# A change to a kernel

A Trainium2 kernel in raw Bass. Each change is traced through the code before it is run; then its result is given, and at the end why.

## The inputs

From the reference program:

~~~python
kernel_name = 'mk_flamingo_gated_d4_seqx_r8_c67b0b'
~~~

The reference program's inputs, by name, type and shape:

~~~text
x: float32 [64, 64, 128]
ctx_1024: float32 [64, 64, 128]
g_xattn: float32 [4]
g_ffn: float32 [4]
L0_xattn_w_q: float32 [128, 128]
L0_xattn_w_k: float32 [128, 128]
L0_xattn_w_v: float32 [128, 128]
L0_ffn_w1: float32 [512, 128]
L0_ffn_conv_w: float32 [512, 1, 3]
L0_ffn_conv_b: float32 [512]
L0_ffn_w2: float32 [128, 512]
L1_xattn_Wq: float32 [128, 16, 64]
L1_xattn_Wk: float32 [128, 16, 64]
L1_xattn_Wv: float32 [128, 16, 64]
L1_xattn_Wo: float32 [16, 64, 128]
L1_ffn_gate_w: float32 [8, 128]
L1_ffn_w_gate: float32 [8, 64, 128]
L1_ffn_w_up: float32 [8, 64, 128]
L1_ffn_w_down: float32 [8, 128, 64]
L2_xattn_Wq: float32 [128, 128]
L2_xattn_bq: float32 [128]
L2_xattn_Wk: float32 [128, 128]
L2_xattn_bk: float32 [128]
L2_xattn_Wv: float32 [128, 128]
L2_xattn_bv: float32 [128]
L2_xattn_Wo: float32 [128, 128]
L2_xattn_bo: float32 [128]
L2_ffn_W_r: float32 [128, 128]
L2_ffn_W_k: float32 [128, 128]
L2_ffn_W_v: float32 [128, 128]
L2_ffn_mu_r: float32 [128]
L2_ffn_mu_k: float32 [128]
L3_xattn_Wq: float32 [128, 128]
L3_xattn_Wk: float32 [128, 128]
L3_xattn_Wv: float32 [128, 128]
L3_xattn_Wo: float32 [128, 128]
L3_ffn_W1: float32 [512, 128]
L3_ffn_b1: float32 [512]
L3_ffn_W2: float32 [128, 512]
L3_ffn_b2: float32 [128]
L3_ffn_scale: float32 []
~~~

## The kernel

This version passes the check below. Parts that the changes do not touch are left out, as marked.

~~~python
from contextlib import ExitStack
import numpy as np
import concourse.bass as bass
from concourse import mybir
F32 = mybir.dt.float32
BF16 = mybir.dt.bfloat16
ALU = mybir.AluOpType
ACT = mybir.ActivationFunctionType
AX = mybir.AxisListType
P = 128
SEQ = 64
NB = P // SEQ
NT = 32
SLOTS = 4
UNROLL = SLOTS
NH = 16
PAIRS = NH // 2
HID = 512
# ... lines 19 to 21 left out
MAGIC = 12582912.0
def live(s, lag):
    return not isinstance(s, int) or 0 <= s - lag < NT
def exists(t):
    return not isinstance(t, int) or t >= 0
# ... lines 27 to 47 left out
class Stream:
# ... lines 49 to 54 left out
        self.xh = self.two("xh", [P, P])
# ... lines 56 to 72 left out
        self.xh_done = self.sem("xh_done")
        self.xtr_done = self.sem("xtr_done")
        self.xT_done = self.sem("xT_done")
        self.o_done = self.sem("o_done")
        self.res_done = self.sem("res_done")
# ... lines 78 to 81 left out
    def sb(self, n, shape, dt=F32):
        return self.c.enter_context(self.nc.sbuf_tensor(f"{self.name}_{n}", shape, dt))
# ... lines 84 to 130 left out
    def bn_first(self, dve, t, n):
        dve.wait_ge(self.x_loaded[n // 2], moved(t, n))
        self.nc.vector.bn_stats(self.bn[n % 2][:, :], self.xin[:, n, :]).then_inc(self.bn_done, 1)
    def bn_second(self, dve, t, p):
        dve.wait_ge(self.bn_done, t + 1)
        dve.sem_inc(self.bn_waited, 1)
        self.nc.vector.bn_aggr(self.mv[p][:, :], self.bn[p][:, :]).then_inc(self.mv_done, 1)
    def bn_third(self, dve, t, p):
        dve.wait_ge(self.mv_done, t + 1)
        if exists(t - 2):
            dve.wait_ge(self.rstd_done, t - 1)
        self.nc.vector.tensor_scalar_add(self.var[p][:, :], self.mv[p][:, 1:2], EPS).then_inc(self.var_done, 1)
    def ln_pow(self, pool, t, p, minus_half):
        pool.wait_ge(self.var_done, t + 1)
        if exists(t - 2):
            pool.wait_ge(self.xh_done, t - 1)
        self.nc.gpsimd.tensor_tensor(self.rstd[p][:, :], self.var[p][:, :], minus_half[:, :],
                                     ALU.pow).then_inc(self.rstd_done, 1)
    def ln_norm(self, dve, t, n):
        p = n % 2
        dve.wait_ge(self.rstd_done, t + 1)
        if exists(t - 2):
            dve.wait_ge(self.xtr_done, t - 1)
        self.nc.vector.tensor_scalar(self.xh[p][:, :], self.xin[:, n, :], self.mv[p][:, 0:1],
                                     self.rstd[p][:, :], ALU.subtract, ALU.mult).then_inc(self.xh_done, 1)
    def x_transpose(self, pe, t, p, psX, ident, ready=None, src=None):
# ... lines 157 to 160 left out
    def x_copy(self, act, t, p, psX, used, per):
        act.wait_ge(self.xtr_done, t + 1)
        if exists(t - 2):
            act.wait_ge(used, per * (t - 1))
        self.nc.scalar.copy(self.xT[p][:, :], psX[:, 0:P]).then_inc(self.xT_done, 1)
    def add_residual(self, dve, t, n, psO, coef):
        dve.wait_ge(self.o_done, t + 1)
        dve.wait_ge(self.res_loaded[n // 2], moved(t, n))
        if exists(t - SLOTS):
            dve.wait_ge(self.stored[n // 2], moved(t - SLOTS, n))
        self.nc.vector.scalar_tensor_tensor(self.xout[:, n, :], psO[:, 0:P], coef, self.xres[:, n, :],
                                            ALU.mult, ALU.add).then_inc(self.res_done, 1)
def prepare(nc, c, w):
    def sb(name, shape, dt=F32):
        return c.enter_context(nc.sbuf_tensor(name, shape, dt))
# ... lines 176 to 205 left out
    WJ = sb("WJ", [P, 3, HID])
# ... lines 207 to 209 left out
    minus_half = sb("minus_half", [P, 1])
    coef2 = sb("coef2", [P, 1])
    mu = {n: sb("l2f_" + n, [P, P]) for n in ("wr0", "wr1", "wk0", "wk1")}
    keep.update(tg=tg, A0=A0, AT=AT, B=B, WJ=WJ, tern2=tern2, bias3=bias3, ones_bf=ones_bf,
                minus_half=minus_half, coef2=coef2, half_gate=half_gate, **mu)
    with ExitStack() as pc:
        def tmp(name, shape, dt=F32):
            return pc.enter_context(nc.sbuf_tensor(name, shape, dt))
# ... lines 218 to 241 left out
        with nc.Block() as block:
# ... lines 243 to 268 left out
            def _(dve):
# ... lines 270 to 279 left out
                for i, wx in enumerate((w1T, w2T)):
                    nc.vector.tensor_reduce(asum[:, i:i + 1], wx[:, :, :], AX.XY, ALU.add,
                                            apply_absolute_value=True).then_inc(sums_ready, 1)
# ... lines 283 to 316 left out
def load_gate(k, i):
    return k["tg"][:, i:i + 1]
def layer0_attention(nc, k, src, dst, ctx):
    LAG = 5
    with ExitStack() as c:
        S = Stream(nc, c, "a0", src, dst, ctx)
        qT, V, E, PT = (S.two(n, [P, P]) for n in ("qT", "V", "E", "PT"))
        nmax, ssum, rinv, coef = (S.two(n, [P, 1]) for n in ("nmax", "ssum", "rinv", "coef"))
        psX, psQ, psV, psS, psPT, psO = (S.bank(n) for n in ("psX", "psQ", "psV", "psS", "psPT", "psO"))
# ... lines 326 to 329 left out
        S.ctx_used = s_done, 1
# ... lines 331 to 342 left out
        def _(pe):
# ... lines 344 to 348 left out
            def project_v(t, n):
                pe.wait_ge(S.ctx_loaded[n // 2], moved(t, n))
                if exists(t - 1):
                    pe.wait_ge(v_copied, t)
                nc.tensor.matmul(psV[:, 0:P], S.ctxT[:, n, :], k["l0_wv"][:, :], start=True, stop=True)\
                    .then_inc(v_done, 1)
# ... lines 355 to 360 left out
            def transpose_p(t, p):
                pe.wait_ge(exp_done, t + 1)
# ... lines 363 to 365 left out
            def values(t, p):
                pe.wait_ge(pt_copied, t + 1)
                pe.wait_ge(v_copied, t + 1)
                if exists(t - 1):
                    pe.wait_ge(S.res_done, t)
                nc.tensor.matmul(psO[:, 0:P], PT[p][:, :], V[p][:, :], start=True, stop=True).then_inc(S.o_done, 1)
            def step(s, n):
                q = n % 2
                if live(s, 4):
                    scores(s - 4, n)
                if live(s, 5):
# ... lines 377 to 388 stand in the diff
            def step(s, n):
                q = n % 2
                if live(s, 5):
                    t, p = s - 5, 1 - q
                    act.wait_ge(ptr_done, t + 1)
                    if exists(t - 2):
                        act.wait_ge(S.o_done, t - 1)
                    nc.scalar.copy(PT[p][:, :], psPT[:, 0:P]).then_inc(pt_copied, 1)
                if live(s, 3):
                    t, p = s - 3, 1 - q
                    act.wait_ge(q_done, t + 1)
# ... lines 400 to 407 stand in the diff
                    if exists(t - 2):
                        act.wait_ge(rinv_done, t - 1)
                    nc.scalar.activation(E[p][:, :], E[p][:, :], ACT.Exp, bias=nmax[p][:, :],
                                         accum_out=ssum[p][:, :]).then_inc(exp_done, 1)
                if live(s, 3):
                    t, p = s - 3, 1 - q
                    act.wait_ge(v_done, t + 1)
# ... lines 415 to 439 stand in the diff
                    if exists(t - 2):
                        dve.wait_ge(ptr_done, t - 1)
                    nc.vector.tensor_tensor(E[p][:, :], psS[:, 0:P], k["causal"][:, :], ALU.add).then_inc(masked, 1)
                if live(s, 1):
                    S.bn_first(dve, s - 1, (n - 1) % SLOTS)
                if live(s, 4):
                    t, p = s - 4, q
                    dve.wait_ge(masked, t + 1)
                    if exists(t - 2):
                        dve.wait_ge(exp_done, t - 1)
                    nc.vector.tensor_reduce(nmax[p][:, :], E[p][:, :], AX.X, ALU.max, negate=True)\
                        .then_inc(max_done, 1)
# ... lines 452 to 461 stand in the diff
    LAG = 6
    with ExitStack() as c:
        S = Stream(nc, c, "f0", src, dst)
        xpad = S.two("xpad", [P, NB, PADDED])
        xq, xd = S.two("xq", [P, P]), S.two("xd", [P, P])
        amax, step1, inv1, amax2, step2, inv2, coef = (
            S.two(n, [P, 1]) for n in ("amax", "step1", "inv1", "amax2", "step2", "inv2", "coef"))
        th, g, gm = (S.two(n, [P, HID]) for n in ("th", "g", "gm"))
        q2 = S.two("q2", [P, HID], BF16)
        q2T = S.two("q2T", [P, HID], BF16)
        magic = S.sb("magic", [P, 1])
        identb = S.sb("identb", [P, P], BF16)
        psX, psO = S.bank("psX"), S.bank("psO")
        psH = [S.bank(f"psH{i}") for i in range(2)]
        psT = S.bank("psT", BF16)
        xT_used = S.sem("xT_used")
        ready, amax_done, step_done, inv_done, round_done, xd_done, h_done, th_done, g_done, amax2_done, \
            step2_done, inv2_done, gm_done, q2_done, coef_done, qtr_done, qT_done = (S.sem(n) for n in (
                "ready", "amax_done", "step_done", "inv_done", "round_done", "xd_done", "h_done", "th_done",
                "g_done", "amax2_done", "step2_done", "inv2_done", "gm_done", "q2_done", "coef_done",
                "qtr_done", "qT_done"))
# ... lines 483 to 487 left out
        def _(pool):
            nc.gpsimd.tensor_copy(identb[:, :], k["ident"][:, :]).then_inc(ready, 1)
            nc.gpsimd.memset(magic[:, :], MAGIC).then_inc(ready, 1)
            for p in range(2):
                nc.gpsimd.memset(xpad[p][:, :, :], 0.0).then_inc(ready, 1)
            def step(s, n):
                q = n % 2
                if live(s, 1):
                    S.ln_pow(pool, s - 1, 1 - q, k["minus_half"])
# ... lines 497 to 511 stand in the diff
                last.then_inc(h_done, 1)
            def transpose_q(t, p):
                pe.wait_ge(q2_done, t + 1)
                if exists(t - 1):
                    pe.wait_ge(qT_done, t)
                for i in range(CH):
                    last = nc.tensor.transpose(psT[:, i * P:(i + 1) * P], q2[p][:, i * P:(i + 1) * P], identb[:, :])
                last.then_inc(qtr_done, 1)
            def down(t, p):
                pe.wait_ge(qT_done, t + 1)
                if exists(t - 1):
                    pe.wait_ge(S.res_done, t)
                for i in range(CH):
                    last = nc.tensor.matmul(psO[:, 0:P], q2T[p][:, i * P:(i + 1) * P], k["tern2"][:, i, :],
                                            start=(i == 0), stop=(i == CH - 1))
                last.then_inc(S.o_done, 1)
# ... lines 528 to 547 stand in the diff
                    if exists(t - 2):
                        act.wait_ge(q2_done, t - 1)
                    nc.scalar.activation(gm[p][:, :], g[p][:, :], ACT.Identity, bias=magic[:, :],
                                         scale=inv2[p][:, :]).then_inc(gm_done, 1)
                if live(s, 3):
                    t, p = s - 3, 1 - q
                    act.wait_ge(h_done, t + 1)
# ... lines 555 to 573 stand in the diff
            def step(s, n):
# ... lines 575 to 580 stand in the diff
                    if exists(t - 2):
# ... lines 582 to 635 stand in the diff
                    nc.vector.tensor_scalar_mul(coef[ph][:, :], step2[ph][:, :], k["coef2"][:, :])\
                        .then_inc(coef_done, 1)
            run_steps(dve, step, LAG)
def softmax_max_sub(dve, nc, nmax, E, psS, t, p, s_done, max_done, sub_done, e_used):
    for hf in range(2):
        dve.wait_ge(s_done, 2 * t + hf + 1)
        if hf == 0:
            if exists(t - 2):
                dve.wait_ge(sub_done, 2 * t - 2)
        nc.vector.tensor_reduce(nmax[p][:, 8 * hf:8 * hf + 8], psS[hf][:, :].rearrange("p (h k) -> p h k", k=SEQ),
                                AX.X, ALU.max).then_inc(max_done, 1)
    for hf in range(2):
# ... lines 648 to 651 left out
        nc.vector.tensor_tensor(E[p][:, hf, :].rearrange("p (h k) -> p h k", k=SEQ),
                                psS[hf][:, :].rearrange("p (h k) -> p h k", k=SEQ),
                                nmax[p][:, 8 * hf:8 * hf + 8].unsqueeze(2).broadcast_to([P, 8, SEQ]),
                                ALU.subtract).then_inc(sub_done, 1)
def layer1_attention(nc, k, src, dst, ctx):
    LAG = 4
    with ExitStack() as c:
        S = Stream(nc, c, "a1", src, dst, ctx)
# ... lines 660 to 663 left out
        rmax, ssum, rinv = (S.two(n, [P, NH]) for n in ("rmax", "ssum", "rinv"))
        psM = [S.bank(f"psM{i}") for i in range(2)]
        psS = [S.bank(f"psS{i}") for i in range(2)]
        psT = [S.bank(f"psT{i}") for i in range(2)]
        psX, psO = S.bank("psX"), S.bank("psO")
# ... lines 669 to 672 left out
        S.ctx_used = proj_done, 8
# ... lines 674 to 693 left out
        def _(pe):
# ... lines 695 to 724 left out
            def values(t, p):
                for hf in range(2):
                    pe.wait_ge(p_done, 2 * t + hf + 1)
                    if exists(t - 1):
                        pe.wait_ge(pt_copied, 2 * t + hf - 1)
                    for i in range(4):
                        last = nc.tensor.transpose(psT[hf][:, i * P:(i + 1) * P], E[p][:, hf, i * P:(i + 1) * P],
                                                   k["ident"][:, :])
                    last.then_inc(ptr_done, 1)
                if exists(t - 1):
                    pe.wait_ge(S.res_done, t)
                for i in range(PAIRS):
                    if i % 4 == 0:
                        pe.wait_ge(pt_copied, 2 * t + i // 4 + 1)
                    for b in range(NB):
                        last = nc.tensor.matmul(psO[64 * b:64 * b + 64, 0:P], PT[p][:, i, 64 * b:64 * b + 64],
                                                U[p][:, b, i, :], start=(i == 0), stop=(i == PAIRS - 1))
                last.then_inc(S.o_done, 1)
# ... lines 743 to 789 left out
        def _(dve):
            def step(s, n):
# ... lines 792 to 798 left out
                if live(s, 3):
                    softmax_max_sub(dve, nc, rmax, E, psS, s - 3, 1 - q, s_done, max_done, sub_done, ptr_done)
                    t, p = s - 3, 1 - q
                    for hf in range(2):
# ... lines 803 to 813 left out
                        nc.vector.reciprocal(rinv[p][:, h8], ssum[p][:, h8]).then_inc(rinv_done, 1)
# ... lines 815 to 817 left out
def layer1_ffn(nc, k, src, dst):
    LAG = 7
    with ExitStack() as c:
        S = Stream(nc, c, "f1", src, dst)
        top, topw, th_top, rwh, coef = (S.two(n, [P, 1]) for n in ("top", "topw", "th_top", "rwh", "coef"))
        ranks, pick = (S.two(n, [P, NE]) for n in ("ranks", "pick"))
        TH, A, Hd = (S.two(n, [P, HID]) for n in ("TH", "A", "Hd"))
        HT = S.two("HT", [P, HID])
        gate2 = S.sb("gate2", [P, 1])
        psX, psL, psT, psO = (S.bank(n) for n in ("psX", "psL", "psT", "psO"))
        psG = [S.bank(f"psG{i}") for i in range(2)]
        psU = [S.bank(f"psU{i}") for i in range(2)]
        ready, l_done, g_done, u_done, top_done, ranks_done, topw_done, pick_done, thtop_done, rwh_done, \
            TH_done, A_done, H_done, picked, coef_done, htr_done, hT_done = (S.sem(n) for n in (
                "ready", "l_done", "g_done", "u_done", "top_done", "ranks_done", "topw_done", "pick_done",
                "thtop_done", "rwh_done", "TH_done", "A_done", "H_done", "picked", "coef_done", "htr_done",
# ... lines 834 to 837 left out
            S.sp_program(sp, LAG)
        @block.gpsimd
# ... lines 840 to 847 stand in the diff
                    pool.wait_ge(pick_done, t + 1)
# ... lines 849 to 854 stand in the diff
            def up(t, p):
                pe.wait_ge(S.xT_done, t + 1)
                if exists(t - 2):
                    pe.wait_ge(A_done, t - 1)
                nc.tensor.matmul(psG[p][:, :], S.xT[p][:, :], k["l1_wgT"][:, :], start=True, stop=True)\
                    .then_inc(g_done, 1)
# ... lines 861 to 875 left out
            def down(t, p):
                pe.wait_ge(hT_done, t + 1)
                if exists(t - 1):
                    pe.wait_ge(S.res_done, t)
# ... lines 880 to 895 left out
        def _(act):
            def step(s, n):
                q = n % 2
                if live(s, 6):
                    t, p = s - 6, q
                    act.wait_ge(htr_done, t + 1)
                    if exists(t - 2):
                        act.wait_ge(S.o_done, t - 1)
                    nc.scalar.copy(HT[p][:, :], psT[:, :]).then_inc(hT_done, 1)
                if live(s, 2):
                    S.x_copy(act, s - 2, q, psX, l_done, 1)
                if live(s, 4):
# ... lines 908 to 913 left out
                    act.wait_ge(g_done, t + 1)
# ... lines 915 to 919 left out
        def _(dve):
            nc.vector.tensor_scalar_mul(gate2[:, :], load_gate(k, 5), 2.0).then_inc(ready, 1)
            dve.wait_ge(ready, 1)
            def step(s, n):
# ... lines 924 to 929 stand in the diff
                        dve.wait_ge(H_done, t5 - 1)
                    nc.vector.scalar_tensor_tensor(A[p5][:, :], TH[p5][:, :], 1.0, psG[p5][:, :], ALU.add, ALU.mult)\
                        .then_inc(A_done, 1)
                if live(s, 4):
# ... lines 934 to 938 left out
                    nc.vector.tensor_reduce(top[p4][:, :], psL[:, 0:NE], AX.X, ALU.max).then_inc(top_done, 1)
                if live(s, 5):
# ... lines 941 to 944 left out
                    nc.vector.tensor_tensor(Hd[p5][:, :], psU[p5][:, :], A[p5][:, :], ALU.mult).then_inc(H_done, 1)
                if live(s, 4):
# ... lines 947 to 954 stand in the diff
                        dve.wait_ge(TH_done, t4 - 1)
                    if exists(t4 - 2):
                        dve.wait_ge(coef_done, t4 - 1)
                    nc.vector.tensor_scalar(rwh[p4][:, :], th_top[p4][:, :], 1.0, 0.25, ALU.add, ALU.mult)\
                        .then_inc(rwh_done, 1)
                    dve.wait_ge(ranks_done, t4 + 1)
                    nc.vector.tensor_reduce(topw[p4][:, :], ranks[p4][:, :], AX.X, ALU.max).then_inc(topw_done, 1)
                if live(s, 1):
                    S.bn_first(dve, s - 1, (n - 1) % SLOTS)
# ... lines 964 to 971 left out
                if live(s, 7):
                    dve.wait_ge(coef_done, s - 6)
# ... lines 974 to 976 left out
                if live(s, 5):
                    dve.wait_ge(rwh_done, t5 + 1)
                    if exists(t5 - 2):
                        dve.wait_ge(S.res_done, t5 - 1)
                    nc.vector.tensor_scalar(coef[p5][:, :], rwh[p5][:, :], rwh[p5][:, :], gate2[:, :],
                                            ALU.mult, ALU.mult).then_inc(coef_done, 1)
            run_steps(dve, step, LAG)
def small_head_attention(nc, k, name, src, dst, ctx, w, rotary, gate):
    LAG = 7
    G = NH // 4
    with ExitStack() as c:
        S = Stream(nc, c, name, src, dst, ctx)
# ... lines 989 to 995 left out
        rmax, rinv = S.two("rmax", [P, NH]), S.two("rinv", [P, NH])
        if rotary:
            rc, rs = S.two("rc", [P, 2, P]), S.two("rs", [P, 2, P])
        psX, psQK, psV, psO = S.bank("psX"), S.bank("psQK"), S.bank("psV"), S.bank("psO")
        psS = [S.bank(f"psS{i}") for i in range(2)]
        psT = [S.bank(f"psT{i}") for i in range(2)]
        o9 = psO[:, P:P + 9 * NH].rearrange("p (h e) -> p h e", e=9)
        ready, qk_done, qk_ready, qj_ready, kg_ready, v_done, v_copied, rc_done, rs_done, s_done, max_done, \
            sub_done, exp_done, ptr_done, pt_copied, pv_done, rinv_done, on_done, otr_done, oT_done = (
# ... lines 1005 to 1008 left out
        S.ctx_used = v_done, 1
# ... lines 1010 to 1038 left out
        def _(pe):
# ... lines 1040 to 1055 left out
            def project_v(t, n):
                if exists(t - 1):
                    pe.wait_ge(v_copied, t)
                for b in range(NB):
                    for j in range(2):
                        last = nc.tensor.matmul(psV[64 * j:64 * j + 64, b * P:(b + 1) * P],
                                                S.ctxT[:, n, 64 * b:64 * b + 64], k[w + "wvT2"][:, j, :],
                                                start=True, stop=True)
                last.then_inc(v_done, 1)
# ... lines 1065 to 1086 left out
            def values(t, p):
                pe.wait_ge(v_copied, t + 1)
                if exists(t - 1):
                    pe.wait_ge(on_done, t)
                if exists(t - 2):
                    pe.wait_ge(S.res_done, t - 1)
                for hf in range(2):
                    pe.wait_ge(pt_copied, 2 * t + hf + 1)
                    for g in range(G):
                        h = 4 * g + 2 * hf
                        for b in range(NB):
                            last = nc.tensor.matmul(o9[64 * b:64 * b + 64, h:h + 2, :],
                                                    PT[p][:, G * hf + g, 64 * b:64 * b + 64], V[p][:, b, h:h + 2, :],
                                                    start=True, stop=True)
                last.then_inc(pv_done, 1)
# ... lines 1102 to 1137 left out
        def _(act):
            act.wait_ge(ready, 10)
            def step(s, n):
# ... lines 1141 to 1190 left out
                if live(s, 4):
# ... lines 1192 to 1195 left out
                    nc.scalar.activation(E[p][:, 1, :], E[p][:, 1, :], ACT.Exp).then_inc(exp_done, 1)
# ... lines 1197 to 1205 left out
        def _(dve):
            dve.wait_ge(ready, 10)
            def rotate(t, p):
# ... lines 1209 to 1213 left out
                nc.vector.tensor_tensor(rc[p][:, :, :], qk, k["rope"][:, 0, :, :], ALU.mult).then_inc(rc_done, 1)
                nc.vector.tensor_tensor(rs[p][:, :, :], qk_swapped, k["rope"][:, 1, :, :], ALU.mult).then_inc(rs_done, 1)
# ... lines 1216 to 1218 left out
                    dve.wait_ge(qj_ready, t - 1)
                if exists(t - 2):
                    dve.wait_ge(kg_ready, G * (t - 1))
# ... lines 1222 to 1227 stand in the diff
                if live(s, 6):
                    dve.wait_ge(pv_done, t + 1)
# ... lines 1230 to 1237 stand in the diff
                        dve.wait_ge(otr_done, t - 1)
# ... lines 1239 to 1246 stand in the diff
                    S.bn_second(dve, s - 1, 1 - q)
                if live(s, 4):
                    softmax_max_sub(dve, nc, rmax, E, psS, s - 4, q, s_done, max_done, sub_done, ptr_done)
                if live(s, 1):
                    S.bn_third(dve, s - 1, 1 - q)
            run_steps(dve, step, LAG)
def layer2_ffn(nc, k, src, dst):
    LAG = 5
    with ExitStack() as c:
        S = Stream(nc, c, "f2", src, dst)
        xpad = S.two("xpad", [P, NB, SEQ + 1])
        thr, kr, k2, mixed = (S.two(n, [P, P]) for n in ("thr", "kr", "k2", "mixed"))
        psX, psR, psK, psO = (S.bank(n) for n in ("psX", "psR", "psK", "psO"))
# ... lines 1260 to 1266 left out
        def _(pool):
            for p in range(2):
                nc.gpsimd.memset(xpad[p][:, :, :], 0.0).then_inc(ready, 1)
# ... lines 1270 to 1275 left out
        def _(pe):
            pe.wait_ge(ready, 2)
            def hidden(t, p):
                now, before = xpad[p][:, :, 1:1 + SEQ], xpad[p][:, :, 0:SEQ]
                pe.wait_ge(S.xT_done, t + 1)
                if exists(t - 1):
                    pe.wait_ge(thr_done, t)
                for x, wx, first in ((now, "wr0", True), (before, "wr1", False)):
                    for b in range(NB):
                        last = nc.tensor.matmul(psR[64 * b:64 * b + 64, 0:P], x[:, b, :], k[wx][:, :],
                                                start=first, stop=not first)
                last.then_inc(r_done, 1)
                if exists(t - 1):
                    pe.wait_ge(kr_done, t)
                psk = psK[:, 0:P].rearrange("p (b s) -> p b s", b=NB)
                nc.tensor.matmul(psk, k["wk0"][:, :], now, start=True, stop=False)
                nc.tensor.matmul(psk, k["wk1"][:, :], before, start=False, stop=True).then_inc(k_done, 1)
# ... lines 1293 to 1307 left out
        def _(act):
            act.wait_ge(ready, 2)
            def step(s, n):
# ... lines 1311 to 1317 left out
                if live(s, 2):
                    t, p = s - 2, q
                    act.wait_ge(S.xtr_done, t + 1)
                    if exists(t - 2):
                        act.wait_ge(k_done, t - 1)
                    nc.scalar.copy(xpad[p][:, :, 1:1 + SEQ], psX[:, 0:P].rearrange("p (b s) -> p b s", b=NB))\
                        .then_inc(S.xT_done, 1)
# ... lines 1325 to 1329 left out
                    nc.scalar.activation(kr[p][:, :], psK[:, 0:P], ACT.Relu).then_inc(kr_done, 1)
            run_steps(act, step, LAG)
        @block.vector
# ... lines 1333 to 1340 stand in the diff
                    dve.wait_ge(thr_done, t + 1)
                    if exists(t - 2):
# ... lines 1343 to 1350 stand in the diff
                    if exists(t - 2):
# ... lines 1352 to 1363 stand in the diff
    with ExitStack() as c:
        S = Stream(nc, c, "f3", src, dst)
# ... lines 1366 to 1369 left out
        Hd = S.two("Hd", [P, HID])
        psX, psA, psB, psH, psD, psO = (S.bank(n) for n in ("psX", "psA", "psB", "psH", "psD", "psO"))
        ready, ab_done, t1_done, up_done, rows_done, h_done, gelu_done, d_done, t2_done, copied = (S.sem(n) for n in (
            "ready", "ab_done", "t1_done", "up_done", "rows_done", "h_done", "gelu_done", "d_done", "t2_done", "copied"))
# ... lines 1374 to 1390 left out
        def _(pe):
# ... lines 1392 to 1408 left out
            def hidden(t, p):
                pe.wait_ge(t1_done, t + 1)
                pe.wait_ge(up_done, t + 1)
                if exists(t - 1):
                    pe.wait_ge(gelu_done, t)
                for i in range(CH):
                    nc.tensor.matmul(psH[:, i * P:(i + 1) * P], k["l3_w1T"][:, i * P:(i + 1) * P], S.xT[p][:, :],
                                     start=True, stop=False)
                    last = nc.tensor.matmul(psH[:, i * P:(i + 1) * P], k["lora_up"][p][:, i * P:(i + 1) * P],
                                            t1[p][:, :], start=False, stop=True)
                last.then_inc(h_done, 1)
# ... lines 1420 to 1455 left out
        def _(act):
            def step(s, n):
                q = n % 2
                if live(s, 2):
                    t, p = s - 2, q
                    act.wait_ge(S.xtr_done, t + 1)
                    if exists(t - 2):
                        act.wait_ge(h_done, t - 1)
                    nc.scalar.copy(S.xT[p][:, :], psX[:, 0:P]).then_inc(copied, 1)
                    if exists(t - 2):
                        act.wait_ge(d_done, t - 1)
                    nc.scalar.copy(lead[p][:, :].rearrange("p (b s) -> p b s", b=NB),
                                   psX[:, 0:P].rearrange("p (b s) -> p b s", b=NB)[:, :, 1:17])\
                        .then_inc(S.xT_done, 1)
                if live(s, 3):
                    t, p = s - 3, 1 - q
                    act.wait_ge(h_done, t + 1)
                    if exists(t - 2):
                        act.wait_ge(S.o_done, t - 1)
                    nc.scalar.activation(Hd[p][:, :], psH[:, :], ACT.Gelu).then_inc(gelu_done, 1)
            run_steps(act, step, LAG)
        @block.vector
# ... lines 1478 to 1483 stand in the diff
                    if exists(t - 2):
                        dve.wait_ge(h_done, t - 1)
                    nc.vector.tensor_tensor(t1[p][0:32, :], psA[0:32, 0:P], k["mask_up"][:, :], ALU.mult)\
                        .then_inc(t1_done, 1)
                    nc.vector.tensor_tensor(
# ... lines 1489 to 1498 stand in the diff
                    if exists(t - 2):
# ... lines 1500 to 1507 stand in the diff
                        dve.wait_ge(S.o_done, t - 1)
                    nc.vector.tensor_tensor(
                        down_rows[p][:, :].rearrange("p (i r) -> p i r", i=CH),
                        psB[:, 0:32].unsqueeze(1).broadcast_to([P, CH, 32]), k["sel_down"][:, :, :], ALU.mult)\
                        .then_inc(rows_done, 1)
                if live(s, 1):
                    S.bn_second(dve, s - 1, 1 - q)
                    S.bn_third(dve, s - 1, 1 - q)
                if live(s, 4):
                    S.add_residual(dve, s - 4, (n - 4) % SLOTS, psO, load_gate(k, 7))
            run_steps(dve, step, LAG)
def build(nc, w, out):
    with ExitStack() as c:
        X = c.enter_context(nc.sbuf_tensor("residual", [P, NT * P], F32))
# ... lines 1522 to 1618 left out
~~~

## The check

Each version is built for the chip and then run in the instruction-level simulator with its race detector on. The run must end, and the outputs must be finite and agree with the reference within bounds. A version can fail by a data race, a semaphore race, a deadlock, NaN or inf, wrong values, a read of memory that it has not written, or a refusal by the build. The simulator fills memory that was never written with NaN and refuses most reads of bytes that still belong to an earlier tile. The race detector takes semaphore waits and drains, with what follows from them, as order. Queue order serves between TensorE's matmuls and transposes, except in the row-tile case below; on another engine it does not order a compute instruction's write after an earlier compute instruction's read, whatever the distance. It also counts as data races, when nothing orders them, two engines on one PSUM bank and 32-partition quadrant, reads included; two matmuls from different row tiles of one tiling mode into one bank and quadrant; and two Pool instructions in which different Q7 cores both read or both write the same 16 partitions, the cores being counted from each operand's start partition. A wait on an engine's compute instruction covers its earlier compute instructions. Most reads of SBUF or PSUM bytes last written under another tensor's name are refused, padding included.

## Change 1, to the kernel above

~~~diff
--- before.py
+++ after.py
@@ -377,12 +377,12 @@
                     transpose_p(s - 5, 1 - q)
                 if live(s, 3):
                     project_q(s - 3, 1 - q)
+                if live(s, 5):
+                    values(s - 5, 1 - q)
+                if live(s, 3):
+                    project_v(s - 3, (n - 3) % SLOTS)
                 if live(s, 2):
                     S.x_transpose(pe, s - 2, q, psX, k["ident"])
-                if live(s, 5):
-                    values(s - 5, 1 - q)
-                if live(s, 3):
-                    project_v(s - 3, (n - 3) % SLOTS)
             run_steps(pe, step, LAG)
         @block.scalar
         def _(act):
@@ -400,8 +400,6 @@
                     if exists(t - 2):
                         act.wait_ge(s_done, t - 1)
                     nc.scalar.copy(qT[p][:, :], psQ[:, 0:P]).then_inc(q_copied, 1)
-                if live(s, 2):
-                    S.x_copy(act, s - 2, q, psX, q_done, 1)
                 if live(s, 4):
                     t, p = s - 4, q
                     act.wait_ge(max_done, t + 1)
@@ -415,25 +413,15 @@
                     if exists(t - 2):
                         act.wait_ge(S.o_done, t - 1)
                     nc.scalar.copy(V[p][:, :], psV[:, 0:P]).then_inc(v_copied, 1)
+                if live(s, 2):
+                    S.x_copy(act, s - 2, q, psX, q_done, 1)
             run_steps(act, step, LAG)
         @block.vector
         def _(dve):
             def step(s, n):
                 q = n % 2
-                if live(s, 5):
-                    t, p = s - 5, 1 - q
-                    dve.wait_ge(exp_done, t + 1)
-                    if exists(t - 2):
-                        dve.wait_ge(coef_done, t - 1)
-                    nc.vector.reciprocal(rinv[p][:, :], ssum[p][:, :]).then_inc(rinv_done, 1)
                 if live(s, 2):
                     S.ln_norm(dve, s - 2, (n - 2) % SLOTS)
-                if live(s, 5):
-                    t, p = s - 5, 1 - q
-                    dve.wait_ge(rinv_done, t + 1)
-                    if exists(t - 2):
-                        dve.wait_ge(S.res_done, t - 1)
-                    nc.vector.tensor_scalar_mul(coef[p][:, :], rinv[p][:, :], load_gate(k, 0)).then_inc(coef_done, 1)
                 if live(s, 4):
                     t, p = s - 4, q
                     dve.wait_ge(s_done, t + 1)
@@ -452,10 +440,22 @@
                 if live(s, 1):
                     S.bn_second(dve, s - 1, 1 - q)
                 if live(s, 5):
+                    t, p = s - 5, 1 - q
+                    dve.wait_ge(exp_done, t + 1)
+                    if exists(t - 2):
+                        dve.wait_ge(coef_done, t - 1)
+                    nc.vector.reciprocal(rinv[p][:, :], ssum[p][:, :]).then_inc(rinv_done, 1)
+                if live(s, 1):
+                    S.bn_third(dve, s - 1, 1 - q)
+                if live(s, 5):
+                    t, p = s - 5, 1 - q
+                    dve.wait_ge(rinv_done, t + 1)
+                    if exists(t - 2):
+                        dve.wait_ge(S.res_done, t - 1)
+                    nc.vector.tensor_scalar_mul(coef[p][:, :], rinv[p][:, :], load_gate(k, 0)).then_inc(coef_done, 1)
+                if live(s, 5):
                     dve.wait_ge(coef_done, s - 4)
                     S.add_residual(dve, s - 5, (n - 5) % SLOTS, psO, coef[1 - q][:, :])
-                if live(s, 1):
-                    S.bn_third(dve, s - 1, 1 - q)
             run_steps(dve, step, LAG)
 def layer0_ffn(nc, k, src, dst):
     PADDED = SEQ + 2
@@ -497,15 +497,17 @@
             run_steps(pool, step, LAG)
         @block.tensor
         def _(pe):
-            def hidden(t, p):
-                pe.wait_ge(S.xT_done, t + 1)
-                if exists(t - 2):
-                    pe.wait_ge(g_done, t - 1)
-                for j in range(3):
-                    for b in range(NB):
-                        last = nc.tensor.matmul(psH[p][64 * b:64 * b + 64, :], xpad[p][:, b, j:j + SEQ],
-                                                k["WJ"][:, j, :], start=(j == 0), stop=False)
-                last.then_inc(xT_used, 1)
+            def hidden_tap(t, p, j):
+                if j == 0:
+                    pe.wait_ge(S.xT_done, t + 1)
+                    if exists(t - 2):
+                        pe.wait_ge(g_done, t - 1)
+                for b in range(NB):
+                    last = nc.tensor.matmul(psH[p][64 * b:64 * b + 64, :], xpad[p][:, b, j:j + SEQ],
+                                            k["WJ"][:, j, :], start=(j == 0), stop=False)
+                if j == 2:
+                    last.then_inc(xT_used, 1)
+            def hidden_bias(t, p):
                 for b in range(NB):
                     last = nc.tensor.matmul(psH[p][64 * b:64 * b + 64, :], k["ones_bf"][:, 0:64], k["bias3"][:, 0:HID],
                                             start=False, stop=True)
@@ -528,20 +530,38 @@
             pe.wait_ge(ready, 4)
             def step(s, n):
                 q = n % 2
+                if live(s, 3):
+                    hidden_tap(s - 3, 1 - q, 0)
                 if live(s, 6):
                     down(s - 6, q)
                 if live(s, 3):
-                    hidden(s - 3, 1 - q)
+                    hidden_tap(s - 3, 1 - q, 1)
+                if live(s, 5):
+                    transpose_q(s - 5, 1 - q)
                 if live(s, 2):
                     S.x_transpose(pe, s - 2, q, psX, k["ident"], ready=xd_done, src=xd)
-                if live(s, 5):
-                    transpose_q(s - 5, 1 - q)
+                if live(s, 3):
+                    hidden_tap(s - 3, 1 - q, 2)
+                    hidden_bias(s - 3, 1 - q)
             run_steps(pe, step, LAG)
         @block.scalar
         def _(act):
             act.wait_ge(ready, 4)
             def step(s, n):
                 q = n % 2
+                if live(s, 5):
+                    t, p = s - 5, 1 - q
+                    act.wait_ge(qtr_done, t + 1)
+                    if exists(t - 2):
+                        act.wait_ge(S.o_done, t - 1)
+                    nc.scalar.copy(q2T[p][:, :], psT[:, 0:HID]).then_inc(qT_done, 1)
+                if live(s, 2):
+                    t, p = s - 2, q
+                    act.wait_ge(S.xtr_done, t + 1)
+                    if exists(t - 2):
+                        act.wait_ge(xT_used, t - 1)
+                    nc.scalar.copy(xpad[p][:, :, 1:1 + SEQ], psX[:, 0:P].rearrange("p (b s) -> p b s", b=NB))\
+                        .then_inc(S.xT_done, 1)
                 if live(s, 4):
                     t, p = s - 4, q
                     act.wait_ge(inv2_done, t + 1)
@@ -555,19 +575,6 @@
                     if exists(t - 2):
                         act.wait_ge(g_done, t - 1)
                     nc.scalar.activation(th[p][:, :], psH[p][:, :], ACT.Tanh, scale=0.5).then_inc(th_done, 1)
-                if live(s, 2):
-                    t, p = s - 2, q
-                    act.wait_ge(S.xtr_done, t + 1)
-                    if exists(t - 2):
-                        act.wait_ge(xT_used, t - 1)
-                    nc.scalar.copy(xpad[p][:, :, 1:1 + SEQ], psX[:, 0:P].rearrange("p (b s) -> p b s", b=NB))\
-                        .then_inc(S.xT_done, 1)
-                if live(s, 5):
-                    t, p = s - 5, 1 - q
-                    act.wait_ge(qtr_done, t + 1)
-                    if exists(t - 2):
-                        act.wait_ge(S.o_done, t - 1)
-                    nc.scalar.copy(q2T[p][:, :], psT[:, 0:HID]).then_inc(qT_done, 1)
             run_steps(act, step, LAG)
         @block.vector
         def _(dve):
@@ -575,6 +582,25 @@
                 q = n % 2
                 ti, pi = s - 2, q
                 tt, ph = s - 4, q
+                if live(s, 2):
+                    S.ln_norm(dve, ti, (n - 2) % SLOTS)
+                if live(s, 1):
+                    S.bn_first(dve, s - 1, (n - 1) % SLOTS)
+                if live(s, 2):
+                    dve.wait_ge(S.xh_done, ti + 1)
+                    nc.vector.tensor_reduce(amax[pi][:, :], S.xh[pi][:, :], AX.X, ALU.max,
+                                            apply_absolute_value=True).then_inc(amax_done, 1)
+                if live(s, 1):
+                    S.bn_second(dve, s - 1, 1 - q)
+                if live(s, 2):
+                    dve.wait_ge(amax_done, ti + 1)
+                    nc.vector.tensor_scalar(step1[pi][:, :], amax[pi][:, :], 1e-5, 1.0 / 127.0, ALU.max, ALU.mult)\
+                        .then_inc(step_done, 1)
+                if live(s, 1):
+                    S.bn_third(dve, s - 1, 1 - q)
+                if live(s, 2):
+                    dve.wait_ge(step_done, ti + 1)
+                    nc.vector.reciprocal(inv1[pi][:, :], step1[pi][:, :]).then_inc(inv_done, 1)
                 if live(s, 5):
                     t, p = s - 5, 1 - q
                     dve.wait_ge(gm_done, t + 1)
@@ -582,54 +608,35 @@
                         dve.wait_ge(qtr_done, t - 1)
                     nc.vector.tensor_scalar_add(q2[p][:, :], gm[p][:, :], -MAGIC).then_inc(q2_done, 1)
                 if live(s, 2):
-                    S.ln_norm(dve, ti, (n - 2) % SLOTS)
+                    dve.wait_ge(inv_done, ti + 1)
+                    nc.vector.tensor_scalar(xq[pi][:, :], S.xh[pi][:, :], inv1[pi][:, :], MAGIC, ALU.mult, ALU.add)\
+                        .then_inc(round_done, 1)
+                if live(s, 6):
+                    dve.wait_ge(coef_done, s - 5)
+                    S.add_residual(dve, s - 6, (n - 6) % SLOTS, psO, coef[q][:, :])
+                if live(s, 2):
+                    dve.wait_ge(round_done, ti + 1)
+                    if exists(ti - 2):
+                        dve.wait_ge(S.xtr_done, ti - 1)
+                    nc.vector.tensor_scalar(xd[pi][:, :], xq[pi][:, :], MAGIC, step1[pi][:, :],
+                                            ALU.subtract, ALU.mult).then_inc(xd_done, 1)
                 if live(s, 4):
                     dve.wait_ge(th_done, tt + 1)
                     if exists(tt - 2):
                         dve.wait_ge(gm_done, tt - 1)
                     nc.vector.scalar_tensor_tensor(g[ph][:, :], th[ph][:, :], 1.0, psH[ph][:, :], ALU.add, ALU.mult)\
                         .then_inc(g_done, 1)
-                if live(s, 2):
-                    dve.wait_ge(S.xh_done, ti + 1)
-                    nc.vector.tensor_reduce(amax[pi][:, :], S.xh[pi][:, :], AX.X, ALU.max,
-                                            apply_absolute_value=True).then_inc(amax_done, 1)
                 if live(s, 4):
                     dve.wait_ge(g_done, tt + 1)
                     nc.vector.tensor_reduce(amax2[ph][:, :], g[ph][:, :], AX.X, ALU.max,
                                             apply_absolute_value=True).then_inc(amax2_done, 1)
-                if live(s, 2):
-                    dve.wait_ge(amax_done, ti + 1)
-                    nc.vector.tensor_scalar(step1[pi][:, :], amax[pi][:, :], 1e-5, 1.0 / 127.0, ALU.max, ALU.mult)\
-                        .then_inc(step_done, 1)
                 if live(s, 4):
                     dve.wait_ge(amax2_done, tt + 1)
                     nc.vector.tensor_scalar(step2[ph][:, :], amax2[ph][:, :], 2e-5, 1.0 / 127.0, ALU.max, ALU.mult)\
                         .then_inc(step2_done, 1)
-                if live(s, 2):
-                    dve.wait_ge(step_done, ti + 1)
-                    nc.vector.reciprocal(inv1[pi][:, :], step1[pi][:, :]).then_inc(inv_done, 1)
                 if live(s, 4):
                     dve.wait_ge(step2_done, tt + 1)
                     nc.vector.reciprocal(inv2[ph][:, :], step2[ph][:, :]).then_inc(inv2_done, 1)
-                if live(s, 2):
-                    dve.wait_ge(inv_done, ti + 1)
-                    nc.vector.tensor_scalar(xq[pi][:, :], S.xh[pi][:, :], inv1[pi][:, :], MAGIC, ALU.mult, ALU.add)\
-                        .then_inc(round_done, 1)
-                if live(s, 1):
-                    S.bn_first(dve, s - 1, (n - 1) % SLOTS)
-                if live(s, 2):
-                    dve.wait_ge(round_done, ti + 1)
-                    if exists(ti - 2):
-                        dve.wait_ge(S.xtr_done, ti - 1)
-                    nc.vector.tensor_scalar(xd[pi][:, :], xq[pi][:, :], MAGIC, step1[pi][:, :],
-                                            ALU.subtract, ALU.mult).then_inc(xd_done, 1)
-                if live(s, 1):
-                    S.bn_second(dve, s - 1, 1 - q)
-                if live(s, 6):
-                    dve.wait_ge(coef_done, s - 5)
-                    S.add_residual(dve, s - 6, (n - 6) % SLOTS, psO, coef[q][:, :])
-                if live(s, 1):
-                    S.bn_third(dve, s - 1, 1 - q)
                 if live(s, 4):
                     if exists(tt - 2):
                         dve.wait_ge(S.res_done, tt - 1)
@@ -840,8 +847,6 @@
         def _(pool):
             def step(s, n):
                 q = n % 2
-                if live(s, 1):
-                    S.ln_pow(pool, s - 1, 1 - q, k["minus_half"])
                 if live(s, 5):
                     t, p = s - 5, 1 - q
                     pool.wait_ge(H_done, t + 1)
@@ -849,6 +854,8 @@
                     hv = Hd[p][:, :].rearrange("p (e i) -> p e i", e=NE)
                     nc.gpsimd.tensor_tensor(hv, hv, pick[p][:, :].unsqueeze(2).broadcast_to([P, NE, HID // NE]),
                                             ALU.mult).then_inc(picked, 1)
+                if live(s, 1):
+                    S.ln_pow(pool, s - 1, 1 - q, k["minus_half"])
             run_steps(pool, step, LAG)
         @block.tensor
         def _(pe):
@@ -924,6 +931,8 @@
                 q = n % 2
                 t4, p4 = s - 4, q
                 t5, p5 = s - 5, 1 - q
+                if live(s, 2):
+                    S.ln_norm(dve, s - 2, (n - 2) % SLOTS)
                 if live(s, 5):
                     dve.wait_ge(TH_done, t5 + 1)
                     if exists(t5 - 2):
@@ -947,8 +956,6 @@
                     dve.wait_ge(top_done, t4 + 1)
                     nc.vector.scalar_tensor_tensor(ranks[p4][:, :], psL[:, 0:NE], top[p4][:, :], k["desc"][:, :],
                                                    ALU.is_equal, ALU.mult).then_inc(ranks_done, 1)
-                if live(s, 2):
-                    S.ln_norm(dve, s - 2, (n - 2) % SLOTS)
                 if live(s, 4):
                     dve.wait_ge(thtop_done, t4 + 1)
                     if exists(t4 - 2):
@@ -1222,6 +1229,8 @@
                 nc.vector.tensor_tensor(QK[p][:, :, :], rc[p][:, :, :], rs[p][:, :, :], ALU.add).then_inc(qk_ready, 1)
             def step(s, n):
                 q = n % 2
+                if live(s, 2):
+                    S.ln_norm(dve, s - 2, (n - 2) % SLOTS)
                 if live(s, 7):
                     S.add_residual(dve, s - 7, (n - 7) % SLOTS, psO, load_gate(k, gate))
                 t, p = s - 6, q
@@ -1230,8 +1239,8 @@
                     if exists(t - 2):
                         dve.wait_ge(on_done, t - 1)
                     nc.vector.reciprocal(rinv[p][:, :].unsqueeze(2), o9[:, :, 8:9]).then_inc(rinv_done, 1)
-                if live(s, 2):
-                    S.ln_norm(dve, s - 2, (n - 2) % SLOTS)
+                if live(s, 1):
+                    S.bn_first(dve, s - 1, (n - 1) % SLOTS)
                 if live(s, 6):
                     dve.wait_ge(rinv_done, t + 1)
                     if exists(t - 2):
@@ -1239,8 +1248,6 @@
                     nc.vector.tensor_tensor(on[p][:, :].rearrange("p (h e) -> p h e", e=8), o9[:, :, 0:8],
                                             rinv[p][:, :].unsqueeze(2).broadcast_to([P, NH, 8]), ALU.mult)\
                         .then_inc(on_done, 1)
-                if live(s, 1):
-                    S.bn_first(dve, s - 1, (n - 1) % SLOTS)
                 if live(s, 3) and rotary:
                     rotate(s - 3, 1 - q)
                 if live(s, 1):
@@ -1333,8 +1340,8 @@
         def _(dve):
             def step(s, n):
                 q = n % 2
-                if live(s, 2):
-                    S.ln_norm(dve, s - 2, (n - 2) % SLOTS)
+                if live(s, 1):
+                    S.bn_first(dve, s - 1, (n - 1) % SLOTS)
                 if live(s, 5):
                     t, p = s - 5, 1 - q
                     dve.wait_ge(S.o_done, t + 1)
@@ -1343,8 +1350,10 @@
                         dve.wait_ge(S.res_done, t - 1)
                     nc.vector.scalar_tensor_tensor(mixed[p][:, :], thr[p][:, :], 1.0, psO[:, 0:P], ALU.add, ALU.mult)\
                         .then_inc(mixed_done, 1)
-                if live(s, 1):
-                    S.bn_first(dve, s - 1, (n - 1) % SLOTS)
+                if live(s, 2):
+                    S.ln_norm(dve, s - 2, (n - 2) % SLOTS)
+                if live(s, 1):
+                    S.bn_second(dve, s - 1, 1 - q)
                 if live(s, 4):
                     t, p = s - 4, q
                     dve.wait_ge(kr_done, t + 1)
@@ -1352,12 +1361,10 @@
                         dve.wait_ge(S.o_done, t - 1)
                     nc.vector.tensor_tensor(k2[p][:, :], kr[p][:, :], kr[p][:, :], ALU.mult).then_inc(k2_done, 1)
                 if live(s, 1):
-                    S.bn_second(dve, s - 1, 1 - q)
+                    S.bn_third(dve, s - 1, 1 - q)
                 if live(s, 5):
                     dve.wait_ge(mixed_done, s - 4)
                     S.add_residual(dve, s - 5, (n - 5) % SLOTS, mixed[1 - q], k["half_gate"][:, 6:7])
-                if live(s, 1):
-                    S.bn_third(dve, s - 1, 1 - q)
             run_steps(dve, step, LAG)
 def layer3_ffn(nc, k, src, dst):
     LAG = 4
@@ -1478,6 +1485,10 @@
         def _(dve):
             def step(s, n):
                 q = n % 2
+                if live(s, 2):
+                    if exists(s - 4):
+                        dve.wait_ge(ab_done, s - 3)
+                    S.ln_norm(dve, s - 2, (n - 2) % SLOTS)
                 if live(s, 3):
                     t, p = s - 3, 1 - q
                     dve.wait_ge(ab_done, t + 1)
@@ -1489,10 +1500,8 @@
                         k["lora_up"][p][0:32, :].rearrange("p (i c) -> p i c", i=CH),
                         psA[0:32, P:2 * P].unsqueeze(1).broadcast_to([32, CH, P]), k["sel_up"][:, :, :], ALU.mult)\
                         .then_inc(up_done, 1)
-                if live(s, 2):
-                    if exists(s - 4):
-                        dve.wait_ge(ab_done, s - 3)
-                    S.ln_norm(dve, s - 2, (n - 2) % SLOTS)
+                if live(s, 1):
+                    S.bn_first(dve, s - 1, (n - 1) % SLOTS)
                 if live(s, 4):
                     t, p = s - 4, q
                     dve.wait_ge(d_done, t + 1)
@@ -1500,8 +1509,6 @@
                         dve.wait_ge(S.o_done, t - 1)
                     nc.vector.tensor_tensor(t2[p][:, :], psD[:, 0:P], k["mask_down"][:, :], ALU.mult)\
                         .then_inc(t2_done, 1)
-                if live(s, 1):
-                    S.bn_first(dve, s - 1, (n - 1) % SLOTS)
                 if live(s, 3):
                     t, p = s - 3, 1 - q
                     if exists(t - 2):
~~~

### Trace

1. Hunks, in order.
- a0 PE: `x_transpose(s-2)` goes behind `values(s-5)` and `project_v(s-3)`; banks psX, psO, psV.
- a0 ACT: `x_copy(s-2)` goes last; psX, xT, `q_done`.
- a0 DVE: rinv and coef of s-5 go behind `bn_second`, with `bn_third` between them; ssum, rinv, coef.
- f0 PE: `hidden` becomes `hidden_tap` j=0,1,2 plus `hidden_bias`, with `down`, `transpose_q` and `x_transpose` between; psH, psO, psT, psX.
- f0 ACT: q2T copy, xpad copy, gm, th. f0 DVE: the s-2 chain first, q2 and the residual inside it, the s-4 chain last.
- f1 Pool: `picked` before `ln_pow`. f1 DVE: `ln_norm` first.
- small heads DVE: `ln_norm` first, `bn_first` before on.
- f2 DVE: bn_first, mixed, ln_norm, bn_second, k2, bn_third, residual.
- f3 DVE: `ln_norm` first, `bn_first` before t2.
No tensor, semaphore or shape is new.

2. a0: can the engines lock? Take s=10. PE: scores(6), transpose_p(5), project_q(7), values(5), project_v(7), x_transpose(8). ACT: PT(5), qT(7), exp(6), V(7), x_copy(8). `project_q(7)` needs xT of tile 7, copied by ACT at the end of step 9. `values(5)` needs `pt_copied` 6, the first ACT copy of step 10, and `S.res_done` 5, from DVE step 9. V(7) needs `S.o_done` 6, from values(5), which precedes `project_v(7)`. `x_copy(8)` needs `q_done` 7, PE step 9. exp(6) needs `rinv_done` 5, that is rinv(4), DVE step 9. DVE mask(6) needs `s_done` 7, the first PE item of step 10. No wait points forward into a later step. Closed.

3. a0: do moved DVE writes still follow reads? rinv(5) overwrites what coef(3) read; `dve.wait_ge(coef_done, t - 1)` with t=5 is 4, tile 3. coef(5) waits `S.res_done` 4. exp rewrites ssum only after `rinv_done, t - 1`. `S.ctx_used = s_done, 1`: does scores(t) still follow project_v(t)? The latter runs in step t+3, the former in t+4, and a wait on scores covers earlier PE work. Closed.

4. f0 accumulation: does a foreign `start=True` clear psH? The Trainium skill (PSUM) limits the clear to the bank and the quadrants written. `down` writes psO, the transposes psT and psX, all separate banks, so the psH[p] group keeps its bits between taps. Tap 0 is still the only start for each 64-partition half, and `last.then_inc(xT_used, 1)` sits on tap 2, the last xpad reader. The bias still follows tap 2 directly and carries `h_done`. Closed by `start=(j == 0)`.

5. f0 waits, s=10. PE tap0(7) needs xT 7 (ACT step 9) and `g_done` 6, that is g(5), DVE step 9. down(4) needs qT(4), ACT step 9. transpose_q(5) needs q2(5), DVE step 10, which needs gm(5), ACT step 9. x_transpose(8) needs xd(8), which lies behind residual(4), which needs down(4), already earlier on PE. ACT opens with the q2T copy(5), needing transpose_q(5); xpad(8) needs x_transpose(8) and `xT_used` 7 (step 9). gm(6) needs inv2(6) at the end of DVE step 10; g(6) there needs th(6), ACT step 9. th(7) needs the bias of PE step 10, and no PE item of step 10 waits on gm(6). Acyclic.

6. f0 write-after-read. `ln_norm(8)` rewrites xh[0], read by amax and xq of tile 6: `xtr_done` 7 follows xd(6), which follows both. step1(8) against xd(6): in step 9, `S.xh_done` 8 is waited, and ln_norm(7) follows xd(6) in queue. g(6) against amax2(4) and gm(4): `gm_done` 5. step2(t) against coef(t-2) in the drain: at s=35, t=31, coef(29) ran last in step 33; amax2(30) in step 34 waits `g_done` 31, a later DVE instruction, so it covers. The tail closes too.

7. First trips of f0: s=2 runs ln_norm(0) and bn_first(1); no waits with t-2 exist. s=1 runs bn_first(0), bn_second(0), bn_third(0) in that order. Closed.

8. f1: Pool step s does picked(s-5) then ln_pow(s-1). At s=10 DVE ln_norm(8) needs ln_pow(8) from Pool step 9, behind picked(4), which needs `H_done` 5 and `pick_done` 5. H(4) is DVE step 9, before ln_norm(8). The pick line is left out; a place within DVE step 9 or earlier serves. All Pool operands start at partition 0, so the cores own the same partitions in both instructions. The ln_norm move to the front removes no wait.

9. Small heads: psO holds both o9 and the projection. Does bn_first between rinv and on, or ln_norm ahead of the residual, expose the bank? Residual, rinv and on keep their mutual order, and `values` still waits `on_done, t` and `S.res_done, t - 1`. ln_norm touches no PSUM. Closed by `pe.wait_ge(on_done, t)`.

10. f3: ln_norm(8) at s=10 waits `ab_done` 7, tile 6. t1(7) waits `ab_done` 8 afterwards, so the earlier place asks for less. bn_first moves before t2 only; it reads xin and writes bn, whose former reader was waited on through `mv_done`.

11. f2, mv: bn_second(9) writes mv[1], read by ln_norm(7) in step 9. bn_first(9) in step 10 follows ln_norm(7), and `bn_done` 10 is waited, so the read is covered even though bn_first now leads ln_norm(8).

12. f2, xin: bn_first(9) now precedes ln_norm(8), so `bn_waited` 10 no longer implies that ln_norm(8) has completed. Is xin slot 0 reloaded on `bn_waited` alone? The load program is left out. A release on `xh_done` would close it; the printed lines decide neither way.

13. f2, waits: mixed(5) needs `S.o_done` 6 and now stands before ln_norm(8). If PE step 10 ran x_transpose(8), needing `xh_done` 9, before the output matmul of tile 5, PE and DVE would wait on each other. The order in PE `step` is left out, so no cycle can be shown. The output matmul needs k2(5), from DVE step 9; with that matmul first, mixed(5) completes. ln_norm(8) itself needs only Pool and `xtr_done` 7. The mixed buffer: `S.res_done` t-1; k2: `S.o_done`. Both keep their waits.

14. Weighing: every printed chain closes. The riskiest move is f2's ln_norm behind mixed and bn_first: a PE cycle first, an xin overwrite second, both resting on unseen lines. The riskiest printed access is the split psH accumulation, closed by separate banks and `start=(j == 0)`. The forecast is a pass, with f2 as the main reserve.

Verdict before the run: it passes the check (chance of passing: 68 in 100).

### Result

The version passed the check.

## Why change 1 passed

A near version failed with a data race:

~~~text
RaceCondition: Single-core race (core 0)
READ(f0_step20) without proper synchronization with prior op WRITE(f0_step20) which is DVE instruction #359, but this READ is only synchronized with DVE instructions through #358.
Prior Instruction I-2470 : DVE TensorScalarPtr wait:S[f0_amax2_done]>=1 out=[dt.float32@f0_step20_set:[[1, 128], [1, 1]]] in=[dt.float32@f0_amax20_set:[[1, 128], [1, 1]], 0.00002, 0.007874015748031496] op0=AluOpType.max reverse0=False op1=AluOpType.mult reverse1=False apply_transpose=False is_tensor_scalar_addr=False is_scalar_tensor_tensor=False is_tensor_tensor_scan=False negate_second_output=False  update:S[f0_step2_done]++1
[cut]
~~~

From that version to this one (the hunks that bear on the fault; one other is left out):

~~~diff
--- before.py
+++ after.py
@@ -636,11 +636,11 @@
                         .then_inc(step2_done, 1)
                 if live(s, 4):
+                    dve.wait_ge(step2_done, tt + 1)
+                    nc.vector.reciprocal(inv2[ph][:, :], step2[ph][:, :]).then_inc(inv2_done, 1)
+                if live(s, 4):
                     if exists(tt - 2):
                         dve.wait_ge(S.res_done, tt - 1)
                     nc.vector.tensor_scalar_mul(coef[ph][:, :], step2[ph][:, :], k["coef2"][:, :])\
                         .then_inc(coef_done, 1)
-                if live(s, 4):
-                    dve.wait_ge(step2_done, tt + 1)
-                    nc.vector.reciprocal(inv2[ph][:, :], step2[ph][:, :]).then_inc(inv2_done, 1)
             run_steps(dve, step, LAG)
 def softmax_max_sub(dve, nc, nmax, E, psS, t, p, s_done, max_done, sub_done, e_used):
~~~

The easiest place to break is the end of the f0 DVE step, where `coef[ph]` is computed from `step2[ph]`. The coef block waits only on `dve.wait_ge(S.res_done, tt - 1)`, and only when `exists(tt - 2)`; it has no wait of its own on the write of step2. In the passing version the inv2 block stands directly before it, and its `dve.wait_ge(step2_done, tt + 1)` also orders step2 before the coef read.

The near version put that block after coef. Its message names I-2470, the TensorScalarPtr that writes `f0_step20`, as DVE #359, while the read is synchronized only through #358. The wait `amax2_done>=1` makes that tile 0. The reader is cut, but step2 has only two readers and inv2 holds its own wait, so it is the tile 0 coef multiply, which waits on nothing there. The printed hunk puts inv2 and its wait ahead of coef.

The rule comes from the check's text: waits and drains, with what follows from them, make order, and queue order serves between TensorE's matmuls and transposes, except in the row-tile case; it does not serve between these two DVE instructions. The Trainium skill's VectorE page agrees that the automatic DRAIN does not make a same-engine read-after-write safe; it measured stale [P,1] scalar operands and a stale tile tail read by a `tensor_copy`, whereas step2 here is a [P,1] tensor input. The near order was not run on a chip.

The trace in hindsight. The forecast was right. The printed waits, recounted, agree with steps 2 to 11. The trace still missed the narrowest point: step 6 tested only the later overwrite, "step2(t) against coef(t-2)", and no step asked which wait orders coef's read after the step2 write of the same tile. Step 14 ranked f2 and the psH accumulation instead. Step 8 leaned partly on the unprinted pick line, and steps 12 and 13 left the load program and PE order of f2 open. The pass settles those doubts for the checker: neither an xin overwrite nor a PE cycle in f2 was reported.

To carry over. When DVE blocks are reordered, check for each read of a DVE result that a wait that covers its producer (on it or on a later DVE compute instruction), or an explicit drain after the producer, still stands earlier in the queue, especially where the reader borrowed that wait from a neighbouring block.
